# A change to a kernel

A Trainium2 kernel in Tile for eight cores. Each change is traced through the code before it is run; then its result is given, and at the end why.

## The inputs

From the reference program:

~~~python
kernel_name = 'mk_seq_preln_d1_jaxref_r4_cc7249'
~~~

The reference program's inputs, by name, type and shape, before any split over the cores:

~~~text
L0_attn_x: bfloat16 [16, 512, 256]
L0_attn_Wq: bfloat16 [256, 256]
L0_attn_bq: bfloat16 [256]
L0_attn_Wk: bfloat16 [256, 256]
L0_attn_bk: bfloat16 [256]
L0_attn_Wv: bfloat16 [256, 256]
L0_attn_bv: bfloat16 [256]
L0_attn_Wo: bfloat16 [256, 256]
L0_ffn_router_w: bfloat16 [8, 256]
L0_ffn_router_b: bfloat16 [8]
L0_ffn_temperature: bfloat16 [1]
L0_ffn_wg: bfloat16 [8, 256, 512]
L0_ffn_wp: bfloat16 [8, 256, 512]
L0_ffn_wo: bfloat16 [8, 512, 256]
~~~

## The kernel

This version passes the check below.

~~~python
from concourse import mybir
from concourse.masks import make_identity
FP = mybir.dt.float32
BF = mybir.dt.bfloat16
U32 = mybir.dt.uint32
A = mybir.ActivationFunctionType
O = mybir.AluOpType
X = mybir.AxisListType.X
def input_shard_spec():
    return {"L0_attn_x": (("core_a", "core_b", "hbm"), None, None)}
def kernel(tc, ins, outs):
    nc = tc.nc
    v, s, g_, pe = nc.vector, nc.scalar, nc.gpsimd, nc.tensor
    x = ins["L0_attn_x"]
    out = outs[0]
    ALL = [list(range(8))]
    with tc.sbuf_pool(name="const", bufs=1) as cp, tc.sbuf_pool(name="work", bufs=2) as wp_, \
            tc.psum_pool(name="psc", bufs=2) as psc, tc.psum_pool(name="pv", bufs=1) as ppv, \
            tc.psum_pool(name="pm", bufs=3) as pm:
        xs = cp.tile([128, 8, 256], BF, name="xs")
        for b in range(2):
            nc.sync.dma_start(out=xs[:, 4 * b:4 * b + 4, :], in_=x[b].rearrange("(c p) e -> p c e", p=128))
        wqk_n = {}
        for nm in ("q", "k"):
            t = cp.tile([128, 4, 256], BF, name=f"wn{nm}")
            g_.memset(t[:], 0.0)
            src = ins["L0_attn_W" + nm][:, :].rearrange("(g i d) e -> i d g e", g=4, i=4)
            for i in range(4):
                nc.sync.dma_start(out=t[32 * i:32 * i + 16, :, :], in_=src[i])
            wqk_n[nm] = t
        wv_n = cp.tile([128, 2, 256], BF, name="wvn")
        nc.sync.dma_start(out=wv_n[:], in_=ins["L0_attn_Wv"][:, :].rearrange("(c p) e -> p c e", p=128))
        wo_n = cp.tile([128, 2, 16, 16], BF, name="won")
        nc.sync.dma_start(out=wo_n[:].rearrange("p c h d -> p c (h d)"), in_=ins["L0_attn_Wo"][:, :].rearrange("(c p) e -> p c e", p=128))
        bqk = {}
        for nm in ("q", "k"):
            t = cp.tile([128, 4], BF, name=f"b{nm}")
            g_.memset(t[:], 0.0)
            src = ins["L0_attn_b" + nm][:].rearrange("(g i d) -> i d g", g=4, i=4)
            for i in range(4):
                nc.sync.dma_start(out=t[32 * i:32 * i + 16, :], in_=src[i])
            bqk[nm] = t
        bv = cp.tile([128, 256], BF, name="bv")
        nc.sync.dma_start(out=bv[:], in_=ins["L0_attn_bv"][:].partition_broadcast(128))
        rb = cp.tile([128, 8], BF, name="rb")
        nc.sync.dma_start(out=rb[:], in_=ins["L0_ffn_router_b"][:].partition_broadcast(128))
        tmp = cp.tile([128, 1], BF, name="tmp")
        nc.sync.dma_start(out=tmp[:], in_=ins["L0_ffn_temperature"][:].partition_broadcast(128))
        rw_n = cp.tile([8, 256], BF, name="rwn")
        nc.sync.dma_start(out=rw_n[:], in_=ins["L0_ffn_router_w"][:, :])
        wg = cp.tile([128, 8, 2, 512], BF, name="wg")
        wpp = cp.tile([128, 8, 2, 512], BF, name="wpp")
        wo = cp.tile([128, 8, 4, 256], BF, name="wo")
        for e in range(8):
            nc.sync.dma_start(out=wg[:, e], in_=ins["L0_ffn_wg"][e].rearrange("(c p) f -> p c f", p=128))
            nc.sync.dma_start(out=wpp[:, e], in_=ins["L0_ffn_wp"][e].rearrange("(c p) f -> p c f", p=128))
            nc.sync.dma_start(out=wo[:, e], in_=ins["L0_ffn_wo"][e].rearrange("(c p) f -> p c f", p=128))
        ident = cp.tile([128, 128], BF, name="ident")
        make_identity(nc, ident[:])
        identf = cp.tile([128, 128], FP, name="identf")
        v.tensor_copy(identf[:], ident[:])
        ones = cp.tile([128, 128], FP, name="ones")
        v.memset(ones[:], 1.0)
        epsc = cp.tile([128, 4], FP, name="epsc")
        v.memset(epsc[:], -0.5)
        io8i = cp.tile([128, 8], mybir.dt.int32, name="io8i")
        g_.iota(io8i[:], pattern=[[1, 8]], base=0, channel_multiplier=0)
        io8 = cp.tile([128, 8], FP, name="io8")
        v.tensor_copy(io8[:], io8i[:])
        invT = cp.tile([128, 1], FP, name="invT")
        v.tensor_scalar(invT[:], tmp[:], 0.1, None, O.max)
        v.reciprocal(invT[:], invT[:])
        bqkf = {}
        for nm in ("q", "k"):
            t = cp.tile([128, 4], FP, name=f"bf{nm}")
            v.tensor_copy(t[:], bqk[nm][:])
            bqkf[nm] = t
        sel4 = cp.tile([128, 4, 32], BF, name="sel4")
        v.tensor_copy(sel4[:].rearrange("p a b -> p (a b)"), ident[:])
        augq = cp.tile([128, 512], BF, name="augq")
        augk = cp.tile([128, 512], BF, name="augk")
        v.memset(augq[:], 0.0)
        v.memset(augk[:], 0.0)
        def rowsum(dst, r):
            v.tensor_reduce(dst, sel4[:, :, r:r + 1].rearrange("p a b -> p (a b)"), X, O.add)
        ind = cp.tile([128, 4], FP, name="ind")
        for r in (16, 17, 18):
            rowsum(ind[:, r - 16:r - 15], r)
        v.tensor_copy(augq[:, 0:1], ind[:, 0:1])
        v.tensor_copy(augq[:, 511:512], ind[:, 1:2])
        v.tensor_scalar(augk[:], augk[:], ind[:, 2:3], None, O.add)
        v.tensor_scalar(augk[:, 511:512], ind[:, 0:1], -4.0e9, ind[:, 2:3], O.mult, O.add)
        v.tensor_scalar(augk[:, 0:1], ind[:, 1:2], -4.0e9, ind[:, 2:3], O.mult, O.add)
        aug = {"q": augq, "k": augk}
        sel = cp.tile([128, 4], BF, name="sel")
        v.tensor_copy(sel[:], sel4[:, :, 16:17].rearrange("p a b -> p (a b)"))
        wT = {}
        for nm in ("q", "k"):
            t = cp.tile([128, 2, 4, 128], BF, name=f"wT{nm}")
            for gi in range(4):
                pt = pm.tile([128, 2, 128], BF, name="ptw", tag="mm")
                for c in range(2):
                    pe.transpose(pt[:, c, :], wqk_n[nm][:, gi, 128 * c:128 * c + 128], ident[:])
                s.copy(t[:, :, gi, :], pt[:])
            wT[nm] = t
        wvT = cp.tile([128, 2, 256], BF, name="wvT")
        for c in range(2):
            pt = pm.tile([128, 2, 128], BF, name="ptv", tag="mm")
            for f in range(2):
                pe.transpose(pt[:, f, :], wv_n[:, f, 128 * c:128 * c + 128], ident[:])
            s.copy(wvT[:, c, :], pt[:].rearrange("p a b -> p (a b)"))
        wo_p = cp.tile([128, 2, 16, 32], BF, name="wop")
        g_.memset(wo_p[:], 0.0)
        for c in range(2):
            g_.tensor_copy(wo_p[:, c, :, 0:16], wo_n[:, c])
        woT = cp.tile([128, 4, 256], BF, name="woT")
        for gi in range(4):
            pt = pm.tile([128, 2, 128], BF, name="pto", tag="mm")
            for c in range(2):
                pe.transpose(pt[:, c, :], wo_p[:, c, 4 * gi:4 * gi + 4, :].rearrange("p a b -> p (a b)"), ident[:])
            s.copy(woT[:, gi, :], pt[:].rearrange("p a b -> p (a b)"))
        rwT = cp.tile([128, 2, 8], BF, name="rwT")
        ptr = pm.tile([128, 2, 8], BF, name="ptr", tag="mm")
        for c in range(2):
            pe.transpose(ptr[:, c, :], rw_n[:, 128 * c:128 * c + 128], ident[0:8, 0:8])
        v.tensor_copy(rwT[:], ptr[:])
        def layernorm(src, dst):
            st = wp_.tile([128, 4, 6], FP, name="st")
            mv = wp_.tile([128, 4, 2], FP, name="mv")
            rs = wp_.tile([128, 4], FP, name="rs")
            for c in range(4):
                v.bn_stats(st[:, c, :], src[:, c, :])
                v.bn_aggr(mv[:, c, :], st[:, c, :])
            g_.tensor_scalar(rs[:], mv[:, :, 1:2].rearrange("p a b -> p (a b)"), 1e-5, None, O.add)
            g_.tensor_tensor(rs[:], rs[:], epsc[:], O.pow)
            for c in range(4):
                v.tensor_scalar(dst[:, c, :], src[:, c, :], mv[:, c, 0:1], rs[:, c:c + 1], O.subtract, O.mult)
        def transpose_tok(src, dst):
            for e in range(2):
                pt = pm.tile([128, 512], BF, name="ptx", tag="mm")
                for c in range(4):
                    pe.transpose(pt[:, 128 * c:128 * c + 128], src[:, c, 128 * e:128 * e + 128], ident[:])
                v.tensor_copy(dst[:, e, :], pt[:])
        qT, kT, vA = [], [], []
        for b in range(2):
            xn = wp_.tile([128, 4, 256], BF, name="xn", bufs=1)
            layernorm(xs[:, 4 * b:4 * b + 4], xn)
            xT = wp_.tile([128, 2, 512], BF, name="xT", bufs=1)
            transpose_tok(xn, xT)
            qt = cp.tile([128, 4, 512], BF, name=f"qt{b}")
            kt = cp.tile([128, 4, 512], BF, name=f"kt{b}")
            va = cp.tile([128, 4, 16, 32], BF, name=f"va{b}")
            g_.memset(va[:, :, :, 16:32], 1.0)
            for gi in range(4):
                for nm, dst in (("k", kt), ("q", qt)):
                    ps = pm.tile([128, 512], FP, name="psq", tag="mm")
                    for c in range(2):
                        pe.matmul(ps[:], wT[nm][:, c, gi, :], xT[:, c, :], start=c == 0, stop=c == 1)
                    v.scalar_tensor_tensor(dst[:, gi, :], ps[:], bqkf[nm][:, gi:gi + 1], aug[nm][:], O.add, O.add)
                if gi == 0:
                    for t in range(4):
                        ps = pm.tile([128, 256], FP, name="psv", tag="mm")
                        for c in range(2):
                            pe.matmul(ps[:], xT[:, c, 128 * t:128 * t + 128], wvT[:, c, :], start=c == 0, stop=c == 1)
                        v.tensor_tensor(va[:, t, :, 0:16], ps[:].rearrange("p (h d) -> p h d", h=16),
                                        bv[:].rearrange("p (h d) -> p h d", h=16), O.add)
            qT.append(qt)
            kT.append(kt)
            vA.append(va)
        mine = [cp.tile([128, 1024], BF, name=f"mine{b}") for b in range(2)]
        every = [cp.tile([128, 8, 1024], BF, name=f"every{b}") for b in range(2)]
        post = []
        def attention(b):
            raw = wp_.tile([128, 4, 512], BF, name="raw")
            att = wp_.tile([128, 4, 512], BF, name="att")
            for gi in range(4):
                po = ppv.tile([128, 512], FP, name="po", tag="po")
                pts = {}
                for pr in range(2):
                    for kc in range(4):
                        ps = psc.tile([128, 2, 512], FP, name="ps", tag="ps")
                        for j in range(2):
                            r = 32 * (2 * pr + j)
                            pe.matmul(ps[:, j, :], kT[b][r:r + 32, gi, 128 * kc:128 * kc + 128], qT[b][r:r + 32, gi, :],
                                      start=True, stop=True, tile_position=(r, 0))
                        p = wp_.tile([128, 2, 512], BF, name="p", bufs=8)
                        s.activation(p[:], ps[:], A.Exp, scale=0.25)
                        pts[pr, kc] = p
                for kc in range(4):
                    for i in range(4):
                        pe.matmul(po[32 * i:32 * i + 32, :], vA[b][:, kc, 4 * gi + i, :], pts[i // 2, kc][:, i % 2, :],
                                  start=kc == 0, stop=kc == 3, tile_position=(0, 32 * i))
                v.tensor_copy(raw[:, gi, :], po[:])
                psm = pm.tile([128, 4, 4], FP, name="psm", tag="mm")
                for t in range(4):
                    pe.matmul(psm[:, t, :], raw[:, gi, 128 * t:128 * t + 128], sel[:], start=True, stop=True)
                rcf = wp_.tile([128, 4, 4], FP, name="rcf")
                rc = wp_.tile([128, 16, 32], BF, name="rc")
                v.reciprocal(rcf[:], psm[:])
                g_.tensor_copy(rc[:], rcf[:].rearrange("p a b -> p (a b)").unsqueeze(2).to_broadcast([128, 16, 32]))
                pb = pm.tile([128, 512], FP, name="pb", tag="mm")
                for t in range(4):
                    pe.matmul(pb[:, 128 * t:128 * t + 128], rc[:, 4 * t:4 * t + 4, :].rearrange("p a b -> p (a b)"), ident[:],
                              start=True, stop=True)
                v.tensor_tensor(att[:, gi, :], pb[:], raw[:, gi, :], O.mult)
            return att
        def after(b, att):
            x1 = wp_.tile([128, 4, 256], FP, name="x1")
            for h in range(2):
                ps = pm.tile([128, 2, 256], FP, name="pswo", tag="mm")
                for t2 in range(2):
                    t = 2 * h + t2
                    for gi in range(4):
                        pe.matmul(ps[:, t2, :], att[:, gi, 128 * t:128 * t + 128], woT[:, gi, :], start=gi == 0, stop=gi == 3)
                v.tensor_tensor(x1[:, 2 * h:2 * h + 2, :], ps[:], xs[:, 4 * b + 2 * h:4 * b + 2 * h + 2, :], O.add)
            xn = wp_.tile([128, 4, 256], BF, name="xn2")
            layernorm(x1, xn)
            xT = wp_.tile([128, 2, 512], BF, name="x2T")
            transpose_tok(xn, xT)
            acc = wp_.tile([128, 4, 256], FP, name="acc")
            g_.tensor_tensor(acc[:], x1[:], xn[:], O.add)
            pl = pm.tile([128, 4, 8], FP, name="pl", tag="mm")
            for t in range(4):
                for c in range(2):
                    pe.matmul(pl[:, t, :], xT[:, c, 128 * t:128 * t + 128], rwT[:, c, :], start=c == 0, stop=c == 1)
            def wt(nm, shape=(128, 4, 8), dt=FP):
                return wp_.tile(list(shape), dt, name=nm)
            def b4(a):
                return a.unsqueeze(2).to_broadcast([128, 4, 8])
            def b8(a):
                return a.unsqueeze(1).to_broadcast([128, 4, 8])
            L = wt("L")
            v.tensor_tensor(L[:], pl[:], b8(rb[:]), O.add)
            rm = wt("rm", (128, 4))
            v.tensor_reduce(rm[:], L[:], X, O.max)
            v.tensor_tensor(L[:], L[:], b4(rm[:]), O.subtract)
            pt = pm.tile([32, 128], FP, name="pt32", tag="mm")
            pe.transpose(pt[:], L[:].rearrange("p a b -> p (a b)"), identf[:])
            cm = wt("cm", (32, 1))
            v.tensor_reduce(cm[:], pt[:], X, O.max)
            pt1 = pm.tile([1, 32], FP, name="pt1", tag="mm")
            pe.transpose(pt1[:], cm[:], identf[0:32, 0:32])
            cm1 = wt("cm1", (1, 8))
            v.tensor_reduce(cm1[:], pt1[:].rearrange("p (a b) -> p b a", a=4), X, O.max)
            pcm = pm.tile([128, 8], FP, name="pcm", tag="mm")
            pe.matmul(pcm[:], ones[0:1, :], cm1[:], start=True, stop=True)
            v.tensor_tensor(L[:], L[:], b8(pcm[:]), O.subtract)
            K = wt("K")
            s.activation(K[:], L[:], A.Exp, scale=invT[:])
            rs = wt("rsk", (128, 4))
            cs = wt("csk", (128, 8))
            for it in range(3):
                v.tensor_reduce(rs[:], K[:], X, O.add)
                v.reciprocal(rs[:], rs[:])
                v.tensor_tensor(K[:], K[:], b4(rs[:]), O.mult)
                pc = pm.tile([128, 4, 8], FP, name="pc", tag="mm")
                pe.matmul(pc[:].rearrange("p a b -> p (a b)"), ones[:], K[:].rearrange("p a b -> p (a b)"), start=True, stop=True)
                v.tensor_reduce(cs[:], pc[:].rearrange("p a b -> p b a"), X, O.add)
                v.reciprocal(cs[:], cs[:])
                v.tensor_tensor(K[:], K[:], b8(cs[:]), O.mult)
            v.tensor_reduce(rs[:], K[:], X, O.add)
            v.tensor_scalar(rs[:], rs[:], 1e-8, None, O.add)
            v.reciprocal(rs[:], rs[:])
            v.tensor_tensor(K[:], K[:], b4(rs[:]), O.mult)
            m8 = wt("m8")
            ix = wt("ix", dt=U32)
            for t in range(4):
                v.max(m8[:, t, :], K[:, t, :])
                v.max_index(ix[:, t, :], m8[:, t, :], K[:, t, :])
            ixf = wt("ixf", (128, 4, 2))
            v.tensor_copy(ixf[:], ix[:, :, 0:2])
            v.tensor_tensor(rs[:], m8[:, :, 0], m8[:, :, 1], O.add)
            v.tensor_scalar(rs[:], rs[:], 1e-8, None, O.add)
            v.reciprocal(rs[:], rs[:])
            o1 = wt("o1")
            o2 = wt("o2")
            v.tensor_tensor(o1[:], b8(io8[:]), b4(ixf[:, :, 0]), O.is_equal)
            v.tensor_tensor(o2[:], b8(io8[:]), b4(ixf[:, :, 1]), O.is_equal)
            v.tensor_tensor(o1[:], o1[:], o2[:], O.add)
            v.tensor_tensor(o1[:], o1[:], K[:], O.mult)
            gw = wt("gw")
            v.tensor_tensor(gw[:], o1[:], b4(rs[:]), O.mult)
            return xT, acc, gw
        def moe(b, xT, acc, gw):
            for e in range(8):
                hT = wp_.tile([128, 4, 512], BF, name="hT")
                for f in range(4):
                    pg = pm.tile([128, 512], FP, name="pg", tag="mm")
                    pp = pm.tile([128, 512], FP, name="pp", tag="mm")
                    for c in range(2):
                        pe.matmul(pg[:], wg[:, e, c, 128 * f:128 * f + 128], xT[:, c, :], start=c == 0, stop=c == 1)
                    for c in range(2):
                        pe.matmul(pp[:], wpp[:, e, c, 128 * f:128 * f + 128], xT[:, c, :], start=c == 0, stop=c == 1)
                    rg = wp_.tile([128, 512], BF, name="rg", bufs=2)
                    if b == 0:
                        v.tensor_scalar(rg[:], pg[:], 0.0, None, O.max)
                    else:
                        s.activation(rg[:], pg[:], A.Relu)
                    v.tensor_tensor(hT[:, f, :], pp[:], rg[:], O.mult)
                for h in range(2):
                    py = pm.tile([128, 2, 256], FP, name="py", tag="mm")
                    for t2 in range(2):
                        t = 2 * h + t2
                        for f in range(4):
                            pe.matmul(py[:, t2, :], hT[:, f, 128 * t:128 * t + 128], wo[:, e, f, :], start=f == 0, stop=f == 3)
                    for t2 in range(2):
                        t = 2 * h + t2
                        dst = mine[b][:].rearrange("p (t d) -> p t d", t=4)[:, t, :] if e == 7 else acc[:, t, :]
                        v.scalar_tensor_tensor(dst, py[:, t2, :], gw[:, t, e:e + 1], acc[:, t, :], O.mult, O.add)
        def send(b):
            with tc.collective(replica_groups=ALL, shared_outs=[every[b][:]], sems=1) as cc:
                (recv,) = cc.sems
                cc.remote_dma_broadcast_einops(every[b][:], mine[b][:], remote_sem=recv, repeat="R p f -> S p R f")
                cc.wait_inc(recv, 16, acquire=[every[b][:]])
            for r in range(8):
                nc.sync.dma_start(out=out[2 * r + b].rearrange("(t p) d -> p t d", p=128),
                                  in_=every[b][:, r, :].rearrange("p (t d) -> p t d", t=4))
        a0 = attention(0)
        a1 = attention(1)
        r0 = after(0, a0)
        moe(0, *r0)
        r1 = after(1, a1)
        moe(1, *r1)
        send(0)
        send(1)
~~~

## The check

Each version is built for the chip and then run in the instruction-level simulator with its race detector on. The run must end, and the outputs must be finite and agree with the reference within bounds. A version can fail by a data race, a semaphore race, a deadlock, NaN or inf, wrong values, a read of memory that it has not written, or a refusal by the build. The simulator fills memory that was never written with NaN and refuses most reads of bytes that still belong to an earlier tile. Tile gives a tile its slot at its first write; tiles of one tag take their slots in the order in which the code first writes them, while other ready work may be reordered; a deadlock over slots is found when the kernel is built.

## Change 1, to the kernel above

~~~diff
--- before.py
+++ after.py
@@ -15,23 +15,18 @@
     out = outs[0]
     ALL = [list(range(8))]
     with tc.sbuf_pool(name="const", bufs=1) as cp, tc.sbuf_pool(name="work", bufs=2) as wp_, \
-            tc.psum_pool(name="psc", bufs=2) as psc, tc.psum_pool(name="pv", bufs=1) as ppv, \
-            tc.psum_pool(name="pm", bufs=3) as pm:
+            tc.psum_pool(name="psc", bufs=3) as psc, tc.psum_pool(name="pm", bufs=2) as pm:
         xs = cp.tile([128, 8, 256], BF, name="xs")
-        for b in range(2):
+        wn = {}
+        for nm in ("k", "q"):
+            wn[nm] = cp.tile([128, 2, 256], BF, name="wn" + nm)
+        def ldx(b):
             nc.sync.dma_start(out=xs[:, 4 * b:4 * b + 4, :], in_=x[b].rearrange("(c p) e -> p c e", p=128))
-        wqk_n = {}
-        for nm in ("q", "k"):
-            t = cp.tile([128, 4, 256], BF, name=f"wn{nm}")
-            g_.memset(t[:], 0.0)
-            src = ins["L0_attn_W" + nm][:, :].rearrange("(g i d) e -> i d g e", g=4, i=4)
-            for i in range(4):
-                nc.sync.dma_start(out=t[32 * i:32 * i + 16, :, :], in_=src[i])
-            wqk_n[nm] = t
+        ldx(0)
+        for nm in ("k", "q"):
+            s.dma_start(out=wn[nm][:], in_=ins["L0_attn_W" + nm][:, :].rearrange("(c p) e -> p c e", p=128))
         wv_n = cp.tile([128, 2, 256], BF, name="wvn")
-        nc.sync.dma_start(out=wv_n[:], in_=ins["L0_attn_Wv"][:, :].rearrange("(c p) e -> p c e", p=128))
-        wo_n = cp.tile([128, 2, 16, 16], BF, name="won")
-        nc.sync.dma_start(out=wo_n[:].rearrange("p c h d -> p c (h d)"), in_=ins["L0_attn_Wo"][:, :].rearrange("(c p) e -> p c e", p=128))
+        s.dma_start(out=wv_n[:], in_=ins["L0_attn_Wv"][:, :].rearrange("(c p) e -> p c e", p=128))
         bqk = {}
         for nm in ("q", "k"):
             t = cp.tile([128, 4], BF, name=f"b{nm}")
@@ -41,13 +36,21 @@
                 nc.sync.dma_start(out=t[32 * i:32 * i + 16, :], in_=src[i])
             bqk[nm] = t
         bv = cp.tile([128, 256], BF, name="bv")
-        nc.sync.dma_start(out=bv[:], in_=ins["L0_attn_bv"][:].partition_broadcast(128))
+        s.dma_start(out=bv[:], in_=ins["L0_attn_bv"][:].partition_broadcast(128))
+        ldx(1)
+        wo_n = cp.tile([128, 2, 256], BF, name="won")
+        nc.sync.dma_start(out=wo_n[:], in_=ins["L0_attn_Wo"][:, :].rearrange("(c p) e -> p c e", p=128))
         rb = cp.tile([128, 8], BF, name="rb")
         nc.sync.dma_start(out=rb[:], in_=ins["L0_ffn_router_b"][:].partition_broadcast(128))
         tmp = cp.tile([128, 1], BF, name="tmp")
         nc.sync.dma_start(out=tmp[:], in_=ins["L0_ffn_temperature"][:].partition_broadcast(128))
         rw_n = cp.tile([8, 256], BF, name="rwn")
         nc.sync.dma_start(out=rw_n[:], in_=ins["L0_ffn_router_w"][:, :])
+        xrT = []
+        for b in range(2):
+            t = cp.tile([128, 2, 512], BF, name=f"xrT{b}")
+            nc.sync.dma_start_transpose(out=t[:], in_=x[b])
+            xrT.append(t)
         wg = cp.tile([128, 8, 2, 512], BF, name="wg")
         wpp = cp.tile([128, 8, 2, 512], BF, name="wpp")
         wo = cp.tile([128, 8, 4, 256], BF, name="wo")
@@ -57,230 +60,318 @@
             nc.sync.dma_start(out=wo[:, e], in_=ins["L0_ffn_wo"][e].rearrange("(c p) f -> p c f", p=128))
         ident = cp.tile([128, 128], BF, name="ident")
         make_identity(nc, ident[:])
-        identf = cp.tile([128, 128], FP, name="identf")
-        v.tensor_copy(identf[:], ident[:])
-        ones = cp.tile([128, 128], FP, name="ones")
-        v.memset(ones[:], 1.0)
-        epsc = cp.tile([128, 4], FP, name="epsc")
-        v.memset(epsc[:], -0.5)
-        io8i = cp.tile([128, 8], mybir.dt.int32, name="io8i")
-        g_.iota(io8i[:], pattern=[[1, 8]], base=0, channel_multiplier=0)
-        io8 = cp.tile([128, 8], FP, name="io8")
-        v.tensor_copy(io8[:], io8i[:])
-        invT = cp.tile([128, 1], FP, name="invT")
-        v.tensor_scalar(invT[:], tmp[:], 0.1, None, O.max)
-        v.reciprocal(invT[:], invT[:])
-        bqkf = {}
-        for nm in ("q", "k"):
-            t = cp.tile([128, 4], FP, name=f"bf{nm}")
-            v.tensor_copy(t[:], bqk[nm][:])
-            bqkf[nm] = t
-        sel4 = cp.tile([128, 4, 32], BF, name="sel4")
-        v.tensor_copy(sel4[:].rearrange("p a b -> p (a b)"), ident[:])
+        halfc = cp.tile([128, 4], FP, name="halfc")
+        g_.memset(halfc[:], -0.5)
+        ind = cp.tile([128, 4], FP, name="ind")
+        sel4 = ident[:].rearrange("p (a b) -> p a b", a=4)
+        for r in (16, 17, 18):
+            v.tensor_reduce(ind[:, r - 16:r - 15], sel4[:, :, r], X, O.add)
         augq = cp.tile([128, 512], BF, name="augq")
         augk = cp.tile([128, 512], BF, name="augk")
-        v.memset(augq[:], 0.0)
-        v.memset(augk[:], 0.0)
-        def rowsum(dst, r):
-            v.tensor_reduce(dst, sel4[:, :, r:r + 1].rearrange("p a b -> p (a b)"), X, O.add)
-        ind = cp.tile([128, 4], FP, name="ind")
-        for r in (16, 17, 18):
-            rowsum(ind[:, r - 16:r - 15], r)
+        g_.memset(augq[:], 0.0)
+        g_.memset(augk[:], 0.0)
         v.tensor_copy(augq[:, 0:1], ind[:, 0:1])
         v.tensor_copy(augq[:, 511:512], ind[:, 1:2])
         v.tensor_scalar(augk[:], augk[:], ind[:, 2:3], None, O.add)
         v.tensor_scalar(augk[:, 511:512], ind[:, 0:1], -4.0e9, ind[:, 2:3], O.mult, O.add)
         v.tensor_scalar(augk[:, 0:1], ind[:, 1:2], -4.0e9, ind[:, 2:3], O.mult, O.add)
         aug = {"q": augq, "k": augk}
-        sel = cp.tile([128, 4], BF, name="sel")
-        v.tensor_copy(sel[:], sel4[:, :, 16:17].rearrange("p a b -> p (a b)"))
+        bqkf = {}
+        for nm in ("q", "k"):
+            t = cp.tile([128, 4], FP, name=f"bf{nm}")
+            g_.tensor_copy(t[:], bqk[nm][:])
+            bqkf[nm] = t
+        identf = cp.tile([128, 128], FP, name="identf")
+        g_.tensor_copy(identf[:], ident[:])
+        ones = cp.tile([128, 128], FP, name="ones")
+        g_.memset(ones[:], 1.0)
+        onesb = cp.tile([128, 128], BF, name="onesb")
+        g_.memset(onesb[:], 1.0)
+        io8i = cp.tile([128, 8], mybir.dt.int32, name="io8i")
+        g_.iota(io8i[:], pattern=[[1, 8]], base=0, channel_multiplier=0)
+        io8 = cp.tile([128, 8], FP, name="io8")
+        g_.tensor_copy(io8[:], io8i[:])
+        invT = cp.tile([128, 1], FP, name="invT")
+        sumrw = cp.tile([128, 8], FP, name="sumrw")
+        rwT = cp.tile([128, 2, 8], BF, name="rwT")
+        woT = cp.tile([128, 2, 272], BF, name="woT")
+        wvT = cp.tile([128, 2, 256], BF, name="wvT")
         wT = {}
-        for nm in ("q", "k"):
-            t = cp.tile([128, 2, 4, 128], BF, name=f"wT{nm}")
-            for gi in range(4):
-                pt = pm.tile([128, 2, 128], BF, name="ptw", tag="mm")
-                for c in range(2):
-                    pe.transpose(pt[:, c, :], wqk_n[nm][:, gi, 128 * c:128 * c + 128], ident[:])
-                s.copy(t[:, :, gi, :], pt[:])
-            wT[nm] = t
-        wvT = cp.tile([128, 2, 256], BF, name="wvT")
-        for c in range(2):
-            pt = pm.tile([128, 2, 128], BF, name="ptv", tag="mm")
+        for nm in ("k", "q"):
+            wT[nm] = cp.tile([128, 2, 16, 32], BF, name="wT" + nm)
+            g_.memset(wT[nm][:], 0.0)
+        def mm(shape, dt=FP, nm="mm"):
+            return pm.tile(list(shape), dt, name=nm, tag="mm")
+        def prep_qk(nm, eng):
+            pt = mm([128, 2, 256], BF)
+            for c in range(2):
+                for f in range(2):
+                    pe.transpose(pt[:, c, 128 * f:128 * f + 128], wn[nm][:, f, 128 * c:128 * c + 128], ident[:])
+            src = pt[:].rearrange("p c (h d) -> p c h d", h=16)
+            (s.copy if eng is s else v.tensor_copy)(wT[nm][:, :, :, 0:16], src)
+        def prep_v():
+            pt = mm([128, 2, 256], BF)
+            for c in range(2):
+                for f in range(2):
+                    pe.transpose(pt[:, c, 128 * f:128 * f + 128], wv_n[:, f, 128 * c:128 * c + 128], ident[:])
+            s.copy(wvT[:], pt[:])
+        def prep_o():
+            pt = mm([128, 2, 256], BF)
+            for c in range(2):
+                for f in range(2):
+                    pe.transpose(pt[:, c, 128 * f:128 * f + 128], wo_n[:, f, 128 * c:128 * c + 128], ident[:])
+            v.tensor_copy(woT[:, :, 0:256], pt[:])
+            ptr = mm([128, 2, 8], BF)
+            for c in range(2):
+                pe.transpose(ptr[:, c, :], rw_n[:, 128 * c:128 * c + 128], ident[0:8, 0:8])
+            v.tensor_copy(rwT[:], ptr[:])
+        def prep_r():
+            pM = mm([128, 3, 8])
+            for c in range(2):
+                for f in range(2):
+                    pe.matmul(pM[:, c, :], wo_n[:, f, 128 * c:128 * c + 128], rwT[:, f, :], start=f == 0, stop=f == 1)
             for f in range(2):
-                pe.transpose(pt[:, f, :], wv_n[:, f, 128 * c:128 * c + 128], ident[:])
-            s.copy(wvT[:, c, :], pt[:].rearrange("p a b -> p (a b)"))
-        wo_p = cp.tile([128, 2, 16, 32], BF, name="wop")
-        g_.memset(wo_p[:], 0.0)
-        for c in range(2):
-            g_.tensor_copy(wo_p[:, c, :, 0:16], wo_n[:, c])
-        woT = cp.tile([128, 4, 256], BF, name="woT")
-        for gi in range(4):
-            pt = pm.tile([128, 2, 128], BF, name="pto", tag="mm")
-            for c in range(2):
-                pe.transpose(pt[:, c, :], wo_p[:, c, 4 * gi:4 * gi + 4, :].rearrange("p a b -> p (a b)"), ident[:])
-            s.copy(woT[:, gi, :], pt[:].rearrange("p a b -> p (a b)"))
-        rwT = cp.tile([128, 2, 8], BF, name="rwT")
-        ptr = pm.tile([128, 2, 8], BF, name="ptr", tag="mm")
-        for c in range(2):
-            pe.transpose(ptr[:, c, :], rw_n[:, 128 * c:128 * c + 128], ident[0:8, 0:8])
-        v.tensor_copy(rwT[:], ptr[:])
-        def layernorm(src, dst):
+                pe.matmul(pM[:, 2, :], onesb[:], rwT[:, f, :], start=f == 0, stop=f == 1)
+            mh = wp_.tile([128, 2, 8], FP, name="mh")
+            v.tensor_copy(woT[:, :, 256:264], pM[:, 0:2, :])
+            v.tensor_copy(mh[:], woT[:, :, 256:264])
+            v.tensor_tensor(woT[:, :, 264:272], pM[:, 0:2, :], mh[:], O.subtract)
+            v.tensor_copy(sumrw[:], pM[:, 2, :])
+            v.tensor_scalar(invT[:], tmp[:], 0.1, None, O.max)
+            v.reciprocal(invT[:], invT[:])
+        def lnstats(src):
             st = wp_.tile([128, 4, 6], FP, name="st")
             mv = wp_.tile([128, 4, 2], FP, name="mv")
             rs = wp_.tile([128, 4], FP, name="rs")
             for c in range(4):
                 v.bn_stats(st[:, c, :], src[:, c, :])
                 v.bn_aggr(mv[:, c, :], st[:, c, :])
-            g_.tensor_scalar(rs[:], mv[:, :, 1:2].rearrange("p a b -> p (a b)"), 1e-5, None, O.add)
-            g_.tensor_tensor(rs[:], rs[:], epsc[:], O.pow)
+            g_.tensor_scalar(rs[:], mv[:, :, 1], 1e-5, None, O.add)
+            g_.tensor_tensor(rs[:], rs[:], halfc[:], O.pow)
+            return mv, rs
+        def lnapply(src, dst, mv, rs, eng):
             for c in range(4):
-                v.tensor_scalar(dst[:, c, :], src[:, c, :], mv[:, c, 0:1], rs[:, c:c + 1], O.subtract, O.mult)
-        def transpose_tok(src, dst):
+                eng.tensor_scalar(dst[:, c, :], src[:, c, :], mv[:, c, 0:1], rs[:, c:c + 1], O.subtract, O.mult)
+        def tr_tok(src, dst, copy):
+            pt = mm([128, 2, 512], BF)
             for e in range(2):
-                pt = pm.tile([128, 512], BF, name="ptx", tag="mm")
                 for c in range(4):
-                    pe.transpose(pt[:, 128 * c:128 * c + 128], src[:, c, 128 * e:128 * e + 128], ident[:])
-                v.tensor_copy(dst[:, e, :], pt[:])
-        qT, kT, vA = [], [], []
+                    pe.transpose(pt[:, e, 128 * c:128 * c + 128], src[:, c, 128 * e:128 * e + 128], ident[:])
+            copy(dst[:], pt[:])
+        qT, kT, vA, xT1 = [], [], [], []
         for b in range(2):
+            qT.append(cp.tile([128, 4, 512], BF, name=f"qt{b}"))
+            kT.append(cp.tile([128, 4, 512], BF, name=f"kt{b}"))
+            va = cp.tile([128, 4, 16, 17], BF, name=f"va{b}")
+            g_.memset(va[:, :, :, 16:17], 1.0)
+            vA.append(va)
+            xT1.append(cp.tile([128, 2, 512], BF, name=f"xT{b}"))
+        def ln1(b, eng):
             xn = wp_.tile([128, 4, 256], BF, name="xn", bufs=1)
-            layernorm(xs[:, 4 * b:4 * b + 4], xn)
-            xT = wp_.tile([128, 2, 512], BF, name="xT", bufs=1)
-            transpose_tok(xn, xT)
-            qt = cp.tile([128, 4, 512], BF, name=f"qt{b}")
-            kt = cp.tile([128, 4, 512], BF, name=f"kt{b}")
-            va = cp.tile([128, 4, 16, 32], BF, name=f"va{b}")
-            g_.memset(va[:, :, :, 16:32], 1.0)
-            for gi in range(4):
-                for nm, dst in (("k", kt), ("q", qt)):
-                    ps = pm.tile([128, 512], FP, name="psq", tag="mm")
-                    for c in range(2):
-                        pe.matmul(ps[:], wT[nm][:, c, gi, :], xT[:, c, :], start=c == 0, stop=c == 1)
-                    v.scalar_tensor_tensor(dst[:, gi, :], ps[:], bqkf[nm][:, gi:gi + 1], aug[nm][:], O.add, O.add)
-                if gi == 0:
-                    for t in range(4):
-                        ps = pm.tile([128, 256], FP, name="psv", tag="mm")
-                        for c in range(2):
-                            pe.matmul(ps[:], xT[:, c, 128 * t:128 * t + 128], wvT[:, c, :], start=c == 0, stop=c == 1)
-                        v.tensor_tensor(va[:, t, :, 0:16], ps[:].rearrange("p (h d) -> p h d", h=16),
-                                        bv[:].rearrange("p (h d) -> p h d", h=16), O.add)
-            qT.append(qt)
-            kT.append(kt)
-            vA.append(va)
+            src = xs[:, 4 * b:4 * b + 4]
+            lnapply(src, xn, *lnstats(src), eng)
+            return xn
+        def qk(b, gi, nm):
+            dst = qT[b] if nm == "q" else kT[b]
+            ps = mm([128, 512])
+            for c in range(2):
+                pe.matmul(ps[:], wT[nm][:, c, 4 * gi:4 * gi + 4, :].rearrange("p a b -> p (a b)"), xT1[b][:, c, :], start=c == 0, stop=c == 1)
+            v.scalar_tensor_tensor(dst[:, gi, :], ps[:], bqkf[nm][:, gi:gi + 1], aug[nm][:], O.add, O.add)
+        def vproj(b, t2):
+            ps = mm([128, 2, 256])
+            for t in range(2):
+                for c in range(2):
+                    pe.matmul(ps[:, t, :], xT1[b][:, c, 128 * (2 * t2 + t):128 * (2 * t2 + t) + 128], wvT[:, c, :], start=c == 0, stop=c == 1)
+            v.tensor_tensor(vA[b][:, 2 * t2:2 * t2 + 2, :, 0:16], ps[:].rearrange("p t (h d) -> p t h d", h=16),
+                            bv[:].rearrange("p (h d) -> p h d", h=16).unsqueeze(1).to_broadcast([128, 2, 16, 16]), O.add)
         mine = [cp.tile([128, 1024], BF, name=f"mine{b}") for b in range(2)]
         every = [cp.tile([128, 8, 1024], BF, name=f"every{b}") for b in range(2)]
-        post = []
-        def attention(b):
-            raw = wp_.tile([128, 4, 512], BF, name="raw")
-            att = wp_.tile([128, 4, 512], BF, name="att")
-            for gi in range(4):
-                po = ppv.tile([128, 512], FP, name="po", tag="po")
-                pts = {}
+        rcp = cp.tile([128, 2, 4, 16], FP, name="rcp")
+        attk = [cp.tile([128, 4, 256], BF, name=f"attk{b}") for b in range(2)]
+        def scores(u):
+            b, gi, kc = u
+            tiles = []
+            for pr in range(2):
+                ps = psc.tile([128, 2, 512], FP, name="ps", tag="ps")
+                tiles.append(ps)
+                for j in range(2):
+                    r = 32 * (2 * pr + j)
+                    pe.matmul(ps[:, j, :], kT[b][r:r + 32, gi, 128 * kc:128 * kc + 128], qT[b][r:r + 32, gi, :],
+                              start=True, stop=True, tile_position=(r, 0))
+            return tiles
+        def exps(tiles):
+            out_ = []
+            for ps in tiles:
+                p = wp_.tile([128, 2, 512], BF, name="p", bufs=8)
+                s.activation(p[:], ps[:], A.Exp, scale=0.25)
+                out_.append(p)
+            return out_
+        pvt = {}
+        def pv(u, ptiles):
+            b, gi, kc = u
+            pvt.setdefault((b, gi), []).append(ptiles)
+            if kc < 3:
+                return
+            po = mm([128, 4, 4, 17])
+            for k in range(4):
                 for pr in range(2):
-                    for kc in range(4):
-                        ps = psc.tile([128, 2, 512], FP, name="ps", tag="ps")
-                        for j in range(2):
-                            r = 32 * (2 * pr + j)
-                            pe.matmul(ps[:, j, :], kT[b][r:r + 32, gi, 128 * kc:128 * kc + 128], qT[b][r:r + 32, gi, :],
-                                      start=True, stop=True, tile_position=(r, 0))
-                        p = wp_.tile([128, 2, 512], BF, name="p", bufs=8)
-                        s.activation(p[:], ps[:], A.Exp, scale=0.25)
-                        pts[pr, kc] = p
-                for kc in range(4):
-                    for i in range(4):
-                        pe.matmul(po[32 * i:32 * i + 32, :], vA[b][:, kc, 4 * gi + i, :], pts[i // 2, kc][:, i % 2, :],
-                                  start=kc == 0, stop=kc == 3, tile_position=(0, 32 * i))
-                v.tensor_copy(raw[:, gi, :], po[:])
-                psm = pm.tile([128, 4, 4], FP, name="psm", tag="mm")
-                for t in range(4):
-                    pe.matmul(psm[:, t, :], raw[:, gi, 128 * t:128 * t + 128], sel[:], start=True, stop=True)
-                rcf = wp_.tile([128, 4, 4], FP, name="rcf")
-                rc = wp_.tile([128, 16, 32], BF, name="rc")
-                v.reciprocal(rcf[:], psm[:])
-                g_.tensor_copy(rc[:], rcf[:].rearrange("p a b -> p (a b)").unsqueeze(2).to_broadcast([128, 16, 32]))
-                pb = pm.tile([128, 512], FP, name="pb", tag="mm")
-                for t in range(4):
-                    pe.matmul(pb[:, 128 * t:128 * t + 128], rc[:, 4 * t:4 * t + 4, :].rearrange("p a b -> p (a b)"), ident[:],
-                              start=True, stop=True)
-                v.tensor_tensor(att[:, gi, :], pb[:], raw[:, gi, :], O.mult)
-            return att
-        def after(b, att):
-            x1 = wp_.tile([128, 4, 256], FP, name="x1")
-            for h in range(2):
-                ps = pm.tile([128, 2, 256], FP, name="pswo", tag="mm")
-                for t2 in range(2):
-                    t = 2 * h + t2
-                    for gi in range(4):
-                        pe.matmul(ps[:, t2, :], att[:, gi, 128 * t:128 * t + 128], woT[:, gi, :], start=gi == 0, stop=gi == 3)
-                v.tensor_tensor(x1[:, 2 * h:2 * h + 2, :], ps[:], xs[:, 4 * b + 2 * h:4 * b + 2 * h + 2, :], O.add)
-            xn = wp_.tile([128, 4, 256], BF, name="xn2")
-            layernorm(x1, xn)
-            xT = wp_.tile([128, 2, 512], BF, name="x2T")
-            transpose_tok(xn, xT)
-            acc = wp_.tile([128, 4, 256], FP, name="acc")
-            g_.tensor_tensor(acc[:], x1[:], xn[:], O.add)
-            pl = pm.tile([128, 4, 8], FP, name="pl", tag="mm")
-            for t in range(4):
-                for c in range(2):
-                    pe.matmul(pl[:, t, :], xT[:, c, 128 * t:128 * t + 128], rwT[:, c, :], start=c == 0, stop=c == 1)
-            def wt(nm, shape=(128, 4, 8), dt=FP):
-                return wp_.tile(list(shape), dt, name=nm)
-            def b4(a):
-                return a.unsqueeze(2).to_broadcast([128, 4, 8])
-            def b8(a):
-                return a.unsqueeze(1).to_broadcast([128, 4, 8])
-            L = wt("L")
-            v.tensor_tensor(L[:], pl[:], b8(rb[:]), O.add)
-            rm = wt("rm", (128, 4))
-            v.tensor_reduce(rm[:], L[:], X, O.max)
-            v.tensor_tensor(L[:], L[:], b4(rm[:]), O.subtract)
-            pt = pm.tile([32, 128], FP, name="pt32", tag="mm")
-            pe.transpose(pt[:], L[:].rearrange("p a b -> p (a b)"), identf[:])
-            cm = wt("cm", (32, 1))
-            v.tensor_reduce(cm[:], pt[:], X, O.max)
-            pt1 = pm.tile([1, 32], FP, name="pt1", tag="mm")
-            pe.transpose(pt1[:], cm[:], identf[0:32, 0:32])
-            cm1 = wt("cm1", (1, 8))
-            v.tensor_reduce(cm1[:], pt1[:].rearrange("p (a b) -> p b a", a=4), X, O.max)
-            pcm = pm.tile([128, 8], FP, name="pcm", tag="mm")
-            pe.matmul(pcm[:], ones[0:1, :], cm1[:], start=True, stop=True)
-            v.tensor_tensor(L[:], L[:], b8(pcm[:]), O.subtract)
-            K = wt("K")
-            s.activation(K[:], L[:], A.Exp, scale=invT[:])
-            rs = wt("rsk", (128, 4))
-            cs = wt("csk", (128, 8))
-            for it in range(3):
+                    for j in range(2):
+                        i = 2 * pr + j
+                        for t in range(4):
+                            pe.matmul(po[:, t, i, :], pvt[b, gi][k][pr][:, j, 128 * t:128 * t + 128], vA[b][:, k, 4 * gi + i, :],
+                                      start=k == 0, stop=k == 3)
+            rc = rcp[:, b, gi, :].rearrange("p (t i) -> p t i", t=4)
+            v.reciprocal(rc, po[:, :, :, 16])
+            v.tensor_tensor(attk[b][:, :, 64 * gi:64 * gi + 64].rearrange("p t (i d) -> p t i d", i=4), po[:, :, :, 0:16],
+                            rc.unsqueeze(3).to_broadcast([128, 4, 4, 16]), O.mult)
+        def wt(nm, shape=(128, 4, 8), dt=FP):
+            return wp_.tile(list(shape), dt, name=nm)
+        def b4(a):
+            return a.unsqueeze(2).to_broadcast([128, 4, 8])
+        def b8(a):
+            return a.unsqueeze(1).to_broadcast([128, 4, 8])
+        res = [None, None]
+        def after(b, tail):
+            ev = s.copy if tail else v.tensor_copy
+            st = {}
+            def s_att():
+                st["aT"] = wp_.tile([128, 2, 512], BF, name="aT")
+                tr_tok(attk[b], st["aT"], ev)
+                st["x1"] = wp_.tile([128, 4, 256], FP, name="x1")
+                st["L"] = wt("L")
+            def s_wo(t):
+                def go():
+                    ps = mm([128, 272])
+                    for c in range(2):
+                        pe.matmul(ps[:], st["aT"][:, c, 128 * t:128 * t + 128], woT[:, c, :], start=c == 0, stop=False)
+                    for c in range(2):
+                        pe.matmul(ps[:, 256:264], xrT[b][:, c, 128 * t:128 * t + 128], rwT[:, c, :], start=False, stop=c == 1)
+                    v.tensor_tensor(st["x1"][:, t, :], ps[:, 0:256], xs[:, 4 * b + t, :], O.add)
+                    v.tensor_reduce(st["L"][:, t, :], ps[:, 256:272].rearrange("p (a e) -> p e a", a=2), X, O.add)
+                return go
+            def s_ln():
+                mv, rs = lnstats(st["x1"])
+                st["xn"] = wp_.tile([128, 4, 256], BF, name="xn2")
+                L = st["L"]
+                t1 = wt("t1")
+                v.tensor_tensor(t1[:], b4(mv[:, :, 0]), b8(sumrw[:]), O.mult)
+                v.tensor_tensor(L[:], L[:], t1[:], O.subtract)
+                v.tensor_tensor(L[:], L[:], b4(rs[:]), O.mult)
+                v.tensor_tensor(L[:], L[:], b8(rb[:]), O.add)
+                rm = wt("rm", (128, 4))
+                v.tensor_reduce(rm[:], L[:], X, O.max)
+                v.tensor_tensor(L[:], L[:], b4(rm[:]), O.subtract)
+                lnapply(st["x1"], st["xn"], mv, rs, v if tail else g_)
+            def s_c1():
+                pt = mm([32, 128])
+                pe.transpose(pt[:], st["L"][:].rearrange("p a b -> p (a b)"), identf[:])
+                st["cm"] = wt("cm", (32, 1))
+                v.tensor_reduce(st["cm"][:], pt[:], X, O.max)
+            def s_c2():
+                pt1 = mm([1, 32])
+                pe.transpose(pt1[:], st["cm"][:], identf[0:32, 0:32])
+                st["cm1"] = wt("cm1", (1, 8))
+                v.tensor_reduce(st["cm1"][:], pt1[:].rearrange("p (a b) -> p b a", a=4), X, O.max)
+            def s_c3():
+                pcm = mm([128, 8])
+                pe.matmul(pcm[:], ones[0:1, :], st["cm1"][:], start=True, stop=True)
+                L = st["L"]
+                v.tensor_tensor(L[:], L[:], b8(pcm[:]), O.subtract)
+                st["K"] = wt("K")
+                s.activation(st["K"][:], L[:], A.Exp, scale=invT[:])
+                st["rs"] = wt("rsk", (128, 4))
+                st["cs"] = wt("csk", (128, 8))
+            def s_xT():
+                st["xT"] = wp_.tile([128, 2, 512], BF, name="x2T")
+                tr_tok(st["xn"], st["xT"], ev)
+                st["acc"] = wp_.tile([128, 4, 256], FP, name="acc")
+                g_.tensor_tensor(st["acc"][:], st["x1"][:], st["xn"][:], O.add)
+            def rown(eps):
+                K, rs = st["K"], st["rs"]
                 v.tensor_reduce(rs[:], K[:], X, O.add)
+                if eps:
+                    v.tensor_scalar(rs[:], rs[:], eps, None, O.add)
                 v.reciprocal(rs[:], rs[:])
                 v.tensor_tensor(K[:], K[:], b4(rs[:]), O.mult)
-                pc = pm.tile([128, 4, 8], FP, name="pc", tag="mm")
-                pe.matmul(pc[:].rearrange("p a b -> p (a b)"), ones[:], K[:].rearrange("p a b -> p (a b)"), start=True, stop=True)
-                v.tensor_reduce(cs[:], pc[:].rearrange("p a b -> p b a"), X, O.add)
-                v.reciprocal(cs[:], cs[:])
-                v.tensor_tensor(K[:], K[:], b8(cs[:]), O.mult)
-            v.tensor_reduce(rs[:], K[:], X, O.add)
-            v.tensor_scalar(rs[:], rs[:], 1e-8, None, O.add)
-            v.reciprocal(rs[:], rs[:])
-            v.tensor_tensor(K[:], K[:], b4(rs[:]), O.mult)
-            m8 = wt("m8")
-            ix = wt("ix", dt=U32)
-            for t in range(4):
-                v.max(m8[:, t, :], K[:, t, :])
-                v.max_index(ix[:, t, :], m8[:, t, :], K[:, t, :])
-            ixf = wt("ixf", (128, 4, 2))
-            v.tensor_copy(ixf[:], ix[:, :, 0:2])
-            v.tensor_tensor(rs[:], m8[:, :, 0], m8[:, :, 1], O.add)
-            v.tensor_scalar(rs[:], rs[:], 1e-8, None, O.add)
-            v.reciprocal(rs[:], rs[:])
-            o1 = wt("o1")
-            o2 = wt("o2")
-            v.tensor_tensor(o1[:], b8(io8[:]), b4(ixf[:, :, 0]), O.is_equal)
-            v.tensor_tensor(o2[:], b8(io8[:]), b4(ixf[:, :, 1]), O.is_equal)
-            v.tensor_tensor(o1[:], o1[:], o2[:], O.add)
-            v.tensor_tensor(o1[:], o1[:], K[:], O.mult)
-            gw = wt("gw")
-            v.tensor_tensor(gw[:], o1[:], b4(rs[:]), O.mult)
-            return xT, acc, gw
+            def s_it(it):
+                def go():
+                    K, cs = st["K"], st["cs"]
+                    rown(None)
+                    pc = mm([128, 4, 8])
+                    pe.matmul(pc[:].rearrange("p a b -> p (a b)"), ones[:], K[:].rearrange("p a b -> p (a b)"), start=True, stop=True)
+                    v.tensor_reduce(cs[:], pc[:].rearrange("p a b -> p b a"), X, O.add)
+                    v.reciprocal(cs[:], cs[:])
+                    v.tensor_tensor(K[:], K[:], b8(cs[:]), O.mult)
+                return go
+            def s_top():
+                K, rs = st["K"], st["rs"]
+                rown(1e-8)
+                m8 = wt("m8")
+                ix = wt("ix", dt=U32)
+                for t in range(4):
+                    v.max(m8[:, t, :], K[:, t, :])
+                    v.max_index(ix[:, t, :], m8[:, t, :], K[:, t, :])
+                ixf = wt("ixf", (128, 4, 2))
+                v.tensor_copy(ixf[:], ix[:, :, 0:2])
+                v.tensor_tensor(rs[:], m8[:, :, 0], m8[:, :, 1], O.add)
+                v.tensor_scalar(rs[:], rs[:], 1e-8, None, O.add)
+                v.reciprocal(rs[:], rs[:])
+                o1 = wt("o1")
+                o2 = wt("o2")
+                v.tensor_tensor(o1[:], b8(io8[:]), b4(ixf[:, :, 0]), O.is_equal)
+                v.tensor_tensor(o2[:], b8(io8[:]), b4(ixf[:, :, 1]), O.is_equal)
+                v.tensor_tensor(o1[:], o1[:], o2[:], O.add)
+                v.tensor_tensor(o1[:], o1[:], K[:], O.mult)
+                gw = wt("gw")
+                v.tensor_tensor(gw[:], o1[:], b4(rs[:]), O.mult)
+                res[b] = (st["xT"], st["acc"], gw)
+            return [s_att] + [s_wo(t) for t in range(4)] + [s_ln, s_c1, s_c2, s_c3, s_xT] + [s_it(i) for i in range(3)] + [s_top]
+        xn = ln1(0, v)
+        prep_qk("k", s)
+        prep_qk("q", s)
+        tr_tok(xn, xT1[0], v.tensor_copy)
+        qk(0, 0, "k")
+        qk(0, 0, "q")
+        units = [(b, gi, kc) for b in range(2) for gi in range(4) for kc in range(4)]
+        bg = {}
+        def at(n, f):
+            bg.setdefault(n, []).append(f)
+        at(0, prep_v)
+        at(0, lambda: vproj(0, 0))
+        at(1, lambda: vproj(0, 1))
+        for gi in (1, 2, 3):
+            at(4 * gi - 3, lambda gi=gi: qk(0, gi, "k"))
+            at(4 * gi - 2, lambda gi=gi: qk(0, gi, "q"))
+        xnb = []
+        at(0, lambda: xnb.append(ln1(1, g_)))
+        at(6, lambda: tr_tok(xnb[0], xT1[1], v.tensor_copy))
+        at(7, prep_o)
+        at(8, prep_r)
+        at(10, lambda: vproj(1, 0))
+        at(11, lambda: vproj(1, 1))
+        at(11, lambda: qk(1, 0, "k"))
+        at(12, lambda: qk(1, 0, "q"))
+        for gi in (1, 2, 3):
+            at(4 * gi + 9, lambda gi=gi: qk(1, gi, "k"))
+            at(4 * gi + 10, lambda gi=gi: qk(1, gi, "q"))
+        for n, f in enumerate(after(0, False)):
+            at(18 + n, f)
+        EN = {mybir.EngineType.PE, mybir.EngineType.Activation}
+        with tc.manual_schedule(engines=EN):
+            pend = scores(units[0])
+            prev = None
+            for n, u in enumerate(units):
+                nxt = scores(units[n + 1]) if n + 1 < len(units) else None
+                pt = exps(pend)
+                for f in bg.get(n, []):
+                    f()
+                if prev is not None:
+                    pv(*prev)
+                prev = (u, pt)
+                pend = nxt
+            pv(*prev)
+            for f in after(1, True):
+                f()
         def moe(b, xT, acc, gw):
             for e in range(8):
                 hT = wp_.tile([128, 4, 512], BF, name="hT")
@@ -315,11 +406,7 @@
             for r in range(8):
                 nc.sync.dma_start(out=out[2 * r + b].rearrange("(t p) d -> p t d", p=128),
                                   in_=every[b][:, r, :].rearrange("p (t d) -> p t d", t=4))
-        a0 = attention(0)
-        a1 = attention(1)
-        r0 = after(0, a0)
-        moe(0, *r0)
-        r1 = after(1, a1)
-        moe(1, *r1)
+        for b in range(2):
+            moe(b, *res[b])
         send(0)
         send(1)
~~~

### Trace

1. The diff, hunk by hunk.
- Pools: `psc` goes from 2 to 3 slots, `pv` is dropped, `pm` goes from 3 to 2.
- Loads: `wn`, `wv_n` and `bv` move to the scalar queue. `wo_n` becomes [128,2,256]. New `xrT` tiles are filled by `dma_start_transpose`.
- Constants: `halfc`, `onesb`, `sumrw`, a widened `woT` [128,2,272], and padded `wT` [128,2,16,32].
- Projections are split into closures: `prep_*`, `qk`, `vproj`, `ln1`. `va` has 17 columns per head.
- Attention: `scores`, `exps`, `pv`. The `p` tiles still have `bufs=8`. `po` is [128,4,4,17] on tag "mm". Results go to `attk` and `rcp`.
- `after` becomes a list of stages with folded router logits.
- Main loop: `tc.manual_schedule(engines=EN)` with PE and Activation. Scores run one unit ahead and `pv` one unit behind.
- Tail: both `moe` calls follow, and the sends are unchanged.

2. PSUM space. A `ps` tile is 2*512*4 = 4096 bytes, two banks. Three slots take six banks. The largest "mm" tiles are 2 KiB: `[128,512]` FP, or `[128,2,512]` BF. Two slots take two banks. The total is 8 of 8, which fits.

3. SBUF space. The large const tiles are the expert weights at 48 KiB, `every` at 32, `qT`/`kT` at 16, and about 40 of others, near 136 KiB. The work pool has `p` at 16 KiB, `x1`, `acc` and `hT` at 8 each, and `xn2`, `aT` and `x2T` at 4 each, with small ones near 58 KiB. The sum is about 194 KiB against roughly 208 usable, so no overflow appears.

4. Do the early operands have writers? `wT` is zeroed whole, then columns 0:16 of each head are filled by `prep_qk`, so rows 16 to 31 of each head group are zero before the aug rows are added. `va` column 16 is memset and 0:16 comes from `vproj`. `woT` columns 0:256 come from `prep_o` at n=7 and 256:272 from `prep_r` at n=8, while `after(0)` starts at n=18. `rwT` is written at n=7 and read at n=8. `xrT` is filled by DMA. GpSimd operations read only SBUF tiles. Nothing is unwritten here.

5. The transposes. Both `dma_start_transpose` calls issue from one queue, sync, with a 2-byte element type, and no other DMA transpose exists. The skill's warning about two transposing streams does not apply.

6. Ordering in the main loop. Each trip n emits `nxt = scores(units[n + 1])`, then `pt = exps(pend)`, then the background, then `pv(*prev)` for unit n-1. With `engines=EN` listing PE and Activation, those engines take the written order. Number the `ps` tiles in write order: unit n owns ps 2n and 2n+1. The `p` tiles are numbered the same way.

First trips: `scores(0)` writes ps0 and ps1. At n=0, `scores(1)` writes ps2 freely, and ps3 waits for ps0 to be released by the exp into p0. That exp needs only ps0 and a free `p` slot, so it runs on Activation while PE waits. This closes for n=0.

n=3: `scores(4)` writes ps8 and ps9. ps8 needs ps5 (exp of unit 2) and ps9 needs ps6 (exp of unit 3 into p6). p6 and p7 are the seventh and eighth of 8 slots, so both exps run. The keys for gi=1 come from `qk(0,1,"k")` at n=1 and "q" at n=2, earlier on PE. This closes.

7. When are `p` slots freed? `pv` begins `pvt.setdefault((b, gi), []).append(ptiles)` and returns when `kc < 3`. So no matmul reads any `p` tile until unit 3's call, which reads all eight, p0 to p7. That call is `pv(*prev)` at trip n=4, the last line of PE work in that trip.

8. Trip n=4 in PE order: `scores(5)` writes ps10 and ps11, then background matmuls, then `pv(unit 3)`.
- ps10 needs ps7, freed by the exp into p7, which ran at n=3.
- ps11 then finds the three slots held by ps8, ps9 and ps10. ps10 belongs to unit 5, whose exp comes later still. So ps11 needs the exp of ps8 or ps9, which is `exps` of unit 4.
- That exp writes p8, the ninth `p` tile. All 8 slots hold p0 to p7, none released.
- Their release needs `pv(unit 3)`, which stands after ps11's matmuls on PE.

The cycle is: PE at ps11 waits for Activation's exp of ps8; that exp waits for a `p` slot; the slot waits for `pv` matmuls behind ps11 on PE.

9. Can anything break the cycle? PE cannot move `pv` forward while `tc.manual_schedule` keeps its order; Activation cannot skip ahead since any later exp also needs a `p` slot. Other engines hold no reads of `p` or `ps`. In the earlier kernel, eight slots sufficed because the matmuls into `po` were written before the next group's scores and exps. Here the look-ahead puts a ninth tile before the first release. A deadlock over slots is found at build time, so this stands ahead of any numerical result.

10. The accumulation in `pv`. The loops are `k` outermost, then `pr`, `j`, `t`, with `start=k == 0`. All 16 groups lie in one bank of 1088 bytes on all four quadrants. The Trainium skill's PSUM page states that a `first_mm` matmul clears the bits of the whole bank over the quadrants it writes. After k=0 only the last group's 17 columns keep their bits. At k=1 the other 15 groups overwrite their k=0 sum, and k=2 and k=3 add. On a chip, keys 0 to 127 drop from numerator and denominator alike, giving finite wrong values. This would be a second fault, reached only if the run got there.

11. `s_wo` starts once per bank with `start=c == 0`, then writes 256:264 with `start=False` onto bits set by the first matmul. This adds correctly, so it closes.

12. Weighing. The slot cycle of step 8 is met at unit 4, the first of the second head group, and holds whatever the timing, provided the PE order is as written. The wrong accumulation of step 10 is certain but needs a finished build. The forecast is a deadlock over the `p` and `ps` slots, with step 10's fault as the alternative if the scheduler lets `pv` pass.

Verdict before the run: it deadlocks (chance of passing: 3 in 100).

### Result

The version deadlocked.

~~~text
concourse.bass_interp.DeadlockException: Deadlock detected!
Tile p_374 (needed by I-375, InstActivation from kernel.py::206) is waiting for a slot of tag 'p' (without tag= or offset=, a tile's tag is its name) of pool 'work' (bufs=8); all of that tag's slots are held by p_290, p_292, p_330, p_332, p_350, p_352, p_364, p_366.
Tile ps_371 (needed by I-372, InstMatmult from kernel.py::199) is waiting for a slot of tag 'ps' (without tag= or offset=, a tile's tag is its name) of pool 'psc' (bufs=3); all of that tag's slots are held by ps_358, ps_361, ps_368.
If the tiles on a line above must be live at the same time, raise bufs= for their tag or give some of them another tag.
Core 0, ins I-373, InstMatmult from kernel.py::199 deadlocked waiting for instruction I-372, InstMatmult from kernel.py::199 to start in instruction I-373
Core 0, ins I-377, InstActivation from kernel.py::206 deadlocked waiting for instruction I-375, InstActivation from kernel.py::206 to start in instruction I-377
Core 0, ins I-379, InstMatmult from kernel.py::221 deadlocked waiting for instruction I-373, InstMatmult from kernel.py::199 to start in instruction I-379
Core 0, ins I-380, InstMatmult from kernel.py::221 deadlocked waiting for instruction I-379, InstMatmult from kernel.py::221 to start in instruction I-380
Core 0, ins I-381, InstMatmult from kernel.py::221 deadlocked waiting for instruction I-380, InstMatmult from kernel.py::221 to start in instruction I-381
Core 0, ins I-383, InstMatmult from kernel.py::221 deadlocked waiting for instruction I-379, InstMatmult from kernels/tile
~~~

## Trying a fix

Step 8 holds: p_374 for I-375 is the ninth `p`, ps_371 for I-372 is ps11, and I-379 is `pv` behind I-373. A repair must supply unit 4's two tiles: ten slots. Putting `k` innermost would cure step 10's interleaved groups. The message's last line is cut.

~~~diff
--- before.py
+++ after.py
@@ -203,5 +203,5 @@
             out_ = []
             for ps in tiles:
-                p = wp_.tile([128, 2, 512], BF, name="p", bufs=8)
+                p = wp_.tile([128, 2, 512], BF, name="p", bufs=10)
                 s.activation(p[:], ps[:], A.Exp, scale=0.25)
                 out_.append(p)
@@ -214,9 +214,9 @@
                 return
             po = mm([128, 4, 4, 17])
-            for k in range(4):
-                for pr in range(2):
-                    for j in range(2):
-                        i = 2 * pr + j
-                        for t in range(4):
+            for pr in range(2):
+                for j in range(2):
+                    i = 2 * pr + j
+                    for t in range(4):
+                        for k in range(4):
                             pe.matmul(po[:, t, i, :], pvt[b, gi][k][pr][:, j, 128 * t:128 * t + 128], vA[b][:, k, 4 * gi + i, :],
                                       start=k == 0, stop=k == 3)
~~~

Eight tiles of a finished group and two of the next unit fit in ten slots, and `pv` frees eight before the eleventh is written. The two added slots take 4 KiB, for near 199 of 208 KiB. With `k` innermost each group in the bank is complete before the next start clears bits. What remains is the layout of `dma_start_transpose` and the folded router logits, whose values no run has checked yet. Chance of passing: 82 in 100.

The patched version passed the check.

The run confirms that the patched version builds and passes; it was not run on a chip. The patch cures the slot deadlock and adds no order, at 4 KiB more of SBUF. "must supply unit 4's two tiles: ten slots" is too strong: nine open this cycle, since ps11 waits only for ps8's exp. The try's "near 199" should be near 198, the trace's 194 and 4. By the same reasoning, writing `pv(*prev)` ahead of `scores` would also open it; neither alternative was run. The new loop order in `pv` was not tested alone.

## Why change 1 failed

With `tc.manual_schedule(engines=EN)` PE and Activation keep the code's order, so a slot whose readers stand behind a blocked instruction on PE cannot be freed. The rule comes from that order and the lists of held slots. Before the change no such schedule stood round these lines: the matmuls into `po` were written straight after a group's eight exps, and no score matmul of the next group stood ahead of them.

On a chip. The build stops while the instructions are being ordered, so no program exists and nothing reaches a chip.

The trace in hindsight. Steps 7 to 9 decided it.

Step 8 is false in one place: "then background matmuls" at trip n=4. No `at(...)` call registers anything for 4: the `qk` calls for batch 0 fall at 1, 2, 5, 6, 9 and 10, and the rest at other trips. The cycle does not need them. Step 10's "one bank of 1088 bytes" is also wrong as worded: 1088 bytes a partition is the size of `po`, and a bank is 2 KiB.

Step 10 named a second fault, k=0 sums lost because `k` is the outermost loop with `start=k == 0` over 16 groups in one bank. No run shows it, since the deadlock came first. The patched version lacks it: `for k in range(4)` is innermost there, so each group ends before the next starts.

To carry over. When engines keep the written order and the readers of a buffered tile come late in it, count the tiles that must be written before the reads that free a slot can run, and compare with `bufs`. Include the tiles whose writing is needed by whatever the instructions ahead of those reads wait for.
